# A change to a kernel

A Trainium2 kernel in Tile. Each change is traced through the code before it is run; then its result is given, and at the end why.

## The inputs

From the reference program:

~~~python
kernel_name = 'mk_gps_d1_gnn_r8_cf39e1'
~~~

The reference program's inputs, by name, type and shape:

~~~text
x: float32 [12500, 256]
src: int32 [200000]
dst: int32 [200000]
edge_weight: float32 [200000]
L0_gnn_W: float32 [256, 256]
L0_gnn_b: float32 [256]
L0_mix_Wqkv: float32 [1536, 256]
L0_mix_Wout: float32 [256, 512]
L0_mix_bout: float32 [256]
L0_ffn_gate_w: float32 [256, 8]
L0_ffn_gate_b: float32 [8]
L0_ffn_w1: float32 [8, 256, 1024]
L0_ffn_b1: float32 [8, 1024]
L0_ffn_w2: float32 [8, 1024, 256]
L0_ffn_b2: float32 [8, 256]
~~~

## The kernel

This version passes the check below. Parts that the changes do not touch are left out, as marked.

~~~python
from contextlib import ExitStack
import concourse.bass as bass
import concourse.tile as tile
from concourse import mybir
from concourse.bass import ds
from concourse._compat import with_exitstack
F32 = mybir.dt.float32
F32R = mybir.dt.float32r
BF = mybir.dt.bfloat16
I32 = mybir.dt.int32
AF = mybir.ActivationFunctionType
OP = mybir.AluOpType
AX = mybir.AxisListType
PSUM = bass.MemoryType.PSUM
DRAM = bass.MemoryType.DRAM
Off = bass.IndirectOffsetOnAxis
N, D, NE = 12500, 256, 200000
H, DH = 8, 64
E, F, CAP = 8, 1024, 1954
EPS = 1e-5
B = 125
NB = -(-N // B)
NL = N - (NB - 1) * B
NP = NB * B
R = 128
NT = -(-N // R)
RL = N - (NT - 1) * R
NS = -(-NB // 4) * 4
EB = 125
EC = NE // EB
CT = 16
NCH = EC // CT
RCS = (20, 30, 40, 48)
RC = RCS[-1]
KW = 6
CH = (0, 9, 28, 52, NCH)
TB = (0, 1, 4, 8)
OWN = (15, 16)
SH = 2
# ... lines 40 to 46 stand in the diff
NOJOB = E * ES
RBR = NOJOB + JR
W = 4
WAVES = ((4, 2), (5, 2), (6, 2), (6, 2), (7, 2), (10, 2), (13, 2), (16, 2), (19, 2), (22, 2))
WEND = 8
HOT = 4096.0
BIG = 1.0e6
FMAX = 3.4028234663852886e38
MAGIC = 12582912.0
@with_exitstack
def gps_layer(ctx: ExitStack, tc: tile.TileContext, x, src, dst, ew, gW, gb, Wqkv, Wout, bout,
              gate_w, gate_b, w1, b1, w2, b2, out):
    nc = tc.nc
    V, S, G, T, SY = nc.vector, nc.scalar, nc.gpsimd, nc.tensor, nc.sync
    ctx.enter_context(tc.manual_schedule())
    cst = ctx.enter_context(tc.tile_pool(name="cst", bufs=1))
    dram = ctx.enter_context(tc.tile_pool(name="dram", bufs=1, space=DRAM))
    xn_d = dram.tile([NT * R, D], F32, name="xn_d")
# ... lines 65 to 73 left out
    G.iota(dif, pattern=[[1, 128]], base=0, channel_multiplier=-1)
    ident = cst.tile([128, 128], F32, name="ident")
    V.tensor_scalar(ident, dif, 0.0, None, op0=OP.is_equal)
    anti = cst.tile([128, 128], F32, name="anti")
    G.iota(dif, pattern=[[1, 128]], base=-127, channel_multiplier=1)
    V.tensor_scalar(anti, dif, 0.0, None, op0=OP.is_equal)
    G.iota(dif, pattern=[[1, 128]], base=0, channel_multiplier=-1)
# ... lines 81 to 83 left out
    V.tensor_scalar(lows, dif, 0.0, None, op0=OP.is_gt)
    V.scalar_tensor_tensor(lows, identb, HOT, lows, op0=OP.mult, op1=OP.add)
    lowi = cst.tile([128, 128], BF, name="lowi")
    V.tensor_scalar(lowi, dif, 0.0, None, op0=OP.is_ge)
    onesb = cst.tile([128, 128], BF, name="onesb")
    V.memset(onesb, 1.0)
    iof = cst.tile([128, 128], F32, name="iof")
    G.iota(iof, pattern=[[1, 128]], base=0, channel_multiplier=0, allow_small_or_imprecise_dtypes=True)
    io4 = cst.tile([128, 128, 4], BF, name="io4")
    V.tensor_copy(io4, iof[:, :, None].to_broadcast([128, 128, 4]))
    ut_i = cst.tile([128, CT, CT + 1], I32, name="ut_i")
    G.iota(ut_i, pattern=[[-1, CT], [1, CT + 1]], base=0, channel_multiplier=0)
    U = cst.tile([128, CT, CT + 1], BF, name="U")
    V.tensor_scalar(U, ut_i, 0.0, None, op0=OP.is_gt)
    brow = cst.tile([2, 2, D], F32, name="brow")
    for k, a in enumerate((gb, bout)):
        SY.dma_start(brow[:, k], bcast(a, 2, D))
# ... lines 101 to 106 left out
    V.tensor_tensor(brow[:, 1], brow[:, 0], bh, op=OP.subtract)
    V.tensor_tensor(brow[:, 0], bh, brow[:, 1], op=OP.subtract)
# ... lines 109 to 115 left out
    def split(hi, lo, v):
        S.activation(hi, v, AF.Copy)
        V.tensor_tensor(lo, v, hi, op=OP.subtract)
    def half(lo, h, l, v):
        if lo:
            V.tensor_tensor(l, v, h, op=OP.subtract)
        else:
            S.activation(h, v, AF.Copy)
    HL = ((0, 0), (0, 1), (1, 0))
    def mul3(p, lhs, rhs, first=True, last=True):
        for i, (h, k) in enumerate(HL):
            for c in range(2):
                T.matmul(p, lhs(h, c), rhs(k, c), start=(first and i == 0 and c == 0), stop=(last and i == 2 and c == 1))
    Mw = cst.tile([128, 2, 2, D], F32R, name="Mw")
    ga = ctx.enter_context(tc.tile_pool(name="ga", bufs=2))
    zr = ga.tile([128, 512], F32, name="zr", bufs=1)
    G.memset(zr, 0.0)
    def zero_fill(v):
        v = v.rearrange("a b -> (a b)").rearrange("(p q) -> p q", p=128)
        per = v.shape[1]
        z = zr if v.dtype == F32 else zr.bitcast(v.dtype)
        w = z.shape[1]
        for q in range(0, per, w):
            n = min(per, q + w) - q
            SY.dma_start(v[:, q:q + n], z[:, :n])
# ... lines 141 to 146 left out
    with tc.tile_pool(name="ep0", bufs=1) as ep0:
# ... lines 148 to 150 left out
        SY.dma_start(si, src.rearrange("(p c) -> p c", p=EB))
        SY.dma_start(di, dst.rearrange("(p c) -> p c", p=EB))
        SY.dma_start(wv, ew.rearrange("(p c) -> p c", p=EB))
# ... lines 154 to 157 left out
        V.tensor_scalar(sb, sf, 1.0 / B, -(B - 1) / (2 * B), op0=OP.mult, op1=OP.add)
        V.tensor_scalar(sb, sb, MAGIC, None, op0=OP.add)
        V.tensor_scalar(sb, sb, MAGIC, None, op0=OP.subtract)
        V.tensor_copy(sbh, sb)
        V.scalar_tensor_tensor(kw[:, 2], sb, -float(B), sf, op0=OP.mult, op1=OP.add)
        V.tensor_scalar(dh, di, 7, None, op0=OP.logical_shift_right)
        V.tensor_copy(kw[:, 0], dh)
        V.tensor_scalar(di, di, 127, None, op0=OP.bitwise_and)
        V.tensor_copy(kw[:, 1], di)
        S.activation(kw[:, 3], wv, AF.Copy)
        G.tensor_tensor(wv, wv, kw[:, 3], op=OP.subtract)
        S.activation(kw[:, 4], wv, AF.Copy)
        G.tensor_tensor(wv, wv, kw[:, 4], op=OP.subtract)
        S.activation(kw[:, 5], wv, AF.Copy)
    for _ in zero_fill(L_d):
# ... lines 173 to 177 left out
    G.iota(odd, pattern=[[1, 1]], base=0, channel_multiplier=1)
    V.tensor_scalar(odd, odd, 1, None, op0=OP.bitwise_and)
    V.tensor_scalar(owned, odd, 128.0 * (OWN[1] - OWN[0]), 128.0 * OWN[0], op0=OP.mult, op1=OP.add)
    lbase = cst.tile([NS, 1], F32, name="lbase")
    G.iota(lbase, pattern=[[1, 1]], base=0, channel_multiplier=KW * LROW, allow_small_or_imprecise_dtypes=True)
# ... lines 183 to 197 left out
    now = dict(P=0.0, E=0.0, V=0.0, A=0.0)
# ... lines 199 to 201 left out
    def sort_one(c):
# ... lines 203 to 205 left out
        V.tensor_tensor(d["O"], io4[:EB, None, :NS].to_broadcast([EB, 4, NS, 4]), wide(sbh[:, cs], NS),
                        op=OP.is_equal)
    def sort_hot(c):
        d = C[c]
        d["pf"] = sps.tile([NS, CT + 1], F32, name="pq")
        for t in range(CT):
            T.matmul(d["pf"], d["O"][:, t // 4, :, t % 4], U[:EB, t, :], start=(t == 0), stop=(t == CT - 1))
        d["oi"] = so.tile([NS, 1], I32, name="oi", bufs=6)
        of = so.tile([NS, 1], F32, name="of")
        V.tensor_scalar(of, cnt[:, 0:1], float(LCAP), float(KW), op0=OP.min, op1=OP.mult)
        V.tensor_add(d["oi"], of, lbase)
    def sort_sum(c):
        d = C[c]
        pf = d.pop("pf")
        d["cc"] = so.tile([NS, CT], BF, name="cc")
        S.activation(d["cc"], pf[:, :CT], AF.Copy)
        d["ck"] = so.tile([NS, 4], F32, name="ck")
        S.activation(d["ck"], pf[:, 4::4], AF.Copy)
    def sort_add(c):
        ck = C[c].pop("ck")
        V.tensor_add(cnt[:, 0:1], cnt[:, 0:1], ck[:, 3:4])
        V.tensor_tensor(cnt[:, 1:5], cnt[:, 1:5], ck, op=OP.max)
        if c + 1 in CH[1:len(TB)]:
            V.tensor_scalar(cnt[:, 0:1], cnt[:, 0:1], 128.0 * TB[CH.index(c + 1)], None, op0=OP.max)
    def sort_count(c, g):
        d = C[c]
        pc = d["pc", g] = sps.tile([EB, 4, NS], F32, name="pc")
        T.matmul(pc, lows[:EB, :EB], d["O"][:, g].rearrange("p s t -> p t s"), start=True, stop=False)
        for t in range(4):
            T.matmul(pc[:, t, :], d["cc"][:, 4 * g + t:4 * g + t + 1].to_broadcast([NS, EB]),
                     identb[:NS, :NS], start=False, stop=(t == 3))
    def by_sum(c, g):
        return c >= CH[1] and g < NA
    def sort_mask(c, g):
        d = C[c]
        if g == 0:
            d["rk"] = so.tile([EB, CT], BF, name="rk")
            if NA < 4 or c < CH[1]:
                d["cb"] = so.tile([EB, 4, NS, 4], BF, name="cb")
        pc = d.pop(("pc", g))
        if not by_sum(c, g):
            S.activation(d["cb"][:, g].rearrange("p s t -> p t s"), pc, AF.Relu, bias=nhot[:EB])
# ... lines 248 to 250 left out
        for t in range(4):
            S.activation(junk, pc[:, t], AF.Relu, bias=nhot[:EB], accum_out=d["ra"][:, 4 * g + t:4 * g + t + 1])
    def sort_fold(c):
        d = C[c]
        a = sum(by_sum(c, g) for g in range(4))
        if a < 4:
            cb = d.pop("cb")
            d["f2"] = so.tile([EB, 4, NS // 2, 4], BF, name="f2")
            V.tensor_tensor(d["f2"][:, a:], cb[:, a:, :NS // 2], cb[:, a:, NS // 2:], op=OP.add)
    def sort_rank(c):
        d = C[c]
        a = sum(by_sum(c, g) for g in range(4))
        if a:
            V.tensor_copy(d["rk"][:, :4 * a], d.pop("ra"))
        if a == 4:
            return
        f2 = d.pop("f2")
        f4 = so.tile([EB, 4, NS // 4, 4], BF, name="f4")
        V.tensor_tensor(f4[:, a:], f2[:, a:, :NS // 4], f2[:, a:, NS // 4:], op=OP.add)
        with nc.allow_low_precision("one term of the sum is not zero"):
            V.tensor_reduce(d["rk"].rearrange("p (g t) -> p g t", t=4)[:, a:], f4[:, a:].rearrange("p g s t -> p g t s"),
                            axis=AX.X, op=OP.add)
    def sort_hit(c):
        d = C[c]
        d["R"] = so.tile([EB, 4, RC, 4], BF, name="R")
        V.tensor_tensor(d["R"], io4[:EB, None, :RC].to_broadcast([EB, 4, RC, 4]), wide(d["rk"], RC), op=OP.is_equal)
# ... lines 277 to 282 left out
    def sort_place(c, g):
# ... lines 284 to 286 left out
        for t in range(4):
            T.matmul(d["pm"][:, :, :RCS[g]], d["O"][:, g, :, t], d["Rm", g][:, :, :, t], start=(g == 0 and t == 0),
                     stop=(g == 3 and t == 3), skip_group_check=True)
    def sort_take(c):
        d = C[c]
        d["ms"] = so.tile([NS, RC, KW], BF, name="ms", bufs=3)
        S.activation(d["ms"].rearrange("p r k -> p k r"), d.pop("pm"), AF.Copy)
    def sort_store(c):
        d = C.pop(c)
        G.indirect_dma_start(out=L_d[:, :], out_offset=Off(ap=d["oi"][:, :1], axis=1),
                             in_=d["ms"].rearrange("p a b -> p (a b)"), in_offset=None)
        now["P"] += 1045
# ... lines 299 to 311 left out
    def sort_gen():
        sort_one(0)
        for i in range(NCH + 3):
            for s, st in enumerate(STEPS):
# ... lines 316 to 320 left out
    with tc.tile_pool(name="zp", bufs=2) as zp:
        xg, mv, rs, xn = {}, {}, {}, {}
        XA = 5
        def ln_load(g):
            nb = min(4, NT - g)
            xg[g] = zp.tile([R, 4, D], F32, name="xg", bufs=XA + 1)
            if g + nb < NT:
                SY.dma_start(xg[g][:, :nb], x[g * R:(g + nb) * R].rearrange("(b p) d -> p b d", p=R))
                return
            V.memset(xg[g][:, nb - 1], 0.0)
            if nb > 1:
                SY.dma_start(xg[g][:, :nb - 1], x[g * R:(NT - 1) * R].rearrange("(b p) d -> p b d", p=R))
            SY.dma_start(xg[g][:RL, nb - 1], x[(NT - 1) * R:])
        def ln_stats(g):
# ... lines 335 to 342 left out
            S.activation(rs[g][:, 0, :nb], mv[g][:, :nb, 1], AF.Sqrt, bias=epsc[:R])
        def ln_norm(g):
            nb = min(4, NT - g)
            r = rs.pop(g)
            V.reciprocal(r[:, 0, :nb], r[:, 0, :nb])
            V.scalar_tensor_tensor(r[:, 1, :nb], mv.pop(g)[:, :nb, 0], -1.0, r[:, 0, :nb], op0=OP.mult, op1=OP.mult)
            xn = zp.tile([R, 4, D], F32, name="xn")
            for b in range(nb):
                S.activation(xn[:, b], xg[g][:, b], AF.Identity, bias=r[:, 1, b:b + 1], scale=r[:, 0, b:b + 1])
            xg.pop(g)
            SY.dma_start(xn_d[g * R:(g + nb) * R].rearrange("(b p) d -> p b d", p=R), xn[:, :nb])
# ... lines 354 to 366 left out
        next(zg)
        for a, v in ((wg, gW.rearrange("(a p) c -> p a c", p=128)), (wo, Wout.rearrange("(a p) c -> p a c", p=128)),
                     (Wq, Wqkv[0:512].rearrange("(a p) c -> p a c", p=128)),
                     (wkv, Wqkv[512:1536].rearrange("(a p) c -> p a c", p=128)),
                     (b1r, b1.rearrange("e (f p) -> (e f) p", p=128)), (b2r, b2)):
            SY.dma_start(a, v)
        sdone0 = lns = 0
        for k, _ in sg:
            sdone0 += 1
            if k == CH[1]:
                break
            while lns < 58 * sdone0 / (8 * CH[1]):
                lns += 1
                next(zg, None)
        for _ in zg:
            pass
    at = wcst.enter_context(tc.tile_pool(name="at", bufs=2, side="right"))
# ... lines 384 to 394 stand in the diff
            if c:
                now[k] = max(now[k], now["P"]) + c
    def fits(cost):
        return all(now[k] <= now["P"] + FT for k, c in zip("EVA", cost) if c)
    class Stream:
        def __init__(self, gen):
            self.gen, self.done, self.ready = gen, False, 0
        def step(self):
            c = next(self.gen, "end")
            if c == "end":
                self.done = True
                return False
            if c is None:
                return False
            spend(c)
            self.ready = max([now[k] for k, v in zip("EVA", c) if v] + [now["P"]])
            return True
    def own(k, u):
# ... lines 413 to 421 stand in the diff
            n *= a
        t = ga.tile([128, LE * n], dt, name=name)
        tw = max(own(k, u) for u in range(2))
        t = t[:, :pairs_of(k) * 2 * tw * n]
        v = t.rearrange("p (a u t k) -> p a u t k", u=2, t=tw, k=n) if last else t.rearrange("p (a u t) -> p a u t", u=2, t=tw)
        ml[k, name, q] = v
        return v
    def lists(k, q):
        gp = pairs_of(k)
        ng = min(gp, NB // 2 - q * gp)
        mt = table(k, q, "mt", BF, KW)
        for u in range(2):
            tb = own(k, u)
            lv = bass.AP(tensor=L_d.tensor, offset=L_d.offset + ((2 * q * gp + u) * LROW + TB[k] * 128) * KW,
                         ap=[[KW * tb, 128], [2 * KW * LROW, ng], [1, KW * tb]])
            SY.dma_start(mt[:, :ng, u, :tb].rearrange("p a b c -> p a (b c)"), lv)
    def parts(k, q):
        gp = pairs_of(k)
        ng = min(gp, NB // 2 - q * gp)
        mt = ml[k, "mt", q]
        ds_ = table(k, q, "dst", I32)
        sl = table(k, q, "sl", F32)
        wt = table(k, q, "wt", F32)
        views = [(slice(0, 1), own(k, 0)), (slice(1, 2), own(k, 1))]
        if own(k, 0) == own(k, 1):
            views = [(slice(0, 2), own(k, 0))]
        for u, tb in views:
            entry(mt[:, :ng, u, :tb], ds_[:, :ng, u, :tb], sl[:, :ng, u, :tb], wt[:, :ng, u, :tb])
            spend((0, 600, 0))
    def entry(m, row, pos, w):
        V.scalar_tensor_tensor(row, m[..., 0], 128.0, m[..., 1], op0=OP.mult, op1=OP.add)
        V.tensor_tensor(w, m[..., 3], m[..., 4], op=OP.add)
        V.tensor_copy(pos, m[..., 2])
        V.tensor_tensor(w, w, m[..., 5], op=OP.add)
    def shared_lists():
        for u in range(2):
            ml["sm", u] = ga.tile([128, NB // 2, SH, KW], BF, name=f"sm{u}", bufs=1)
            lv = bass.AP(tensor=L_d.tensor, offset=L_d.offset + (u * LROW + OWN[u] * 128) * KW,
                         ap=[[KW * SH, 128], [2 * KW * LROW, NB // 2], [1, KW * SH]])
            SY.dma_start(ml["sm", u].rearrange("p a b c -> p a (b c)"), lv)
    def shared_parts():
        e = []
        for u in range(2):
            e.append(ga.tile([128, NB // 2, SH, 3], F32, name=f"se{u}", bufs=1))
            entry(ml["sm", u], *(e[u][:, :, :, i] for i in range(3)))
        p = aps.tile([128, NB // 2, SH, 3], F32, name="acc", bufs=2)
        T.matmul(p.rearrange("p a b c -> p (a b c)"), anti, e[1].rearrange("p a b c -> p (a b c)"), start=True, stop=True)
        S.activation(e[1], p, AF.Copy)
        ml["sd"] = ga.tile([128, NB // 2, SH], I32, name="sds", bufs=1)
        V.tensor_tensor(ml["sd"], e[0][:, :, :, 0], e[1][:, :, ::-1, 0], op=OP.add)
        V.tensor_tensor(e[0][:, :, :, 1], e[0][:, :, :, 1], e[1][:, :, ::-1, 1], op=OP.add)
        ml["se"] = e
    def tile_of(k, i):
        l = pair_tiles(k)
        p, r = divmod(i, len(l))
# ... lines 477 to 503 stand in the diff
        return pre.setdefault((k, i), bool(TWICE) and k == len(TB) - 1 and i % TWICE[1] < TWICE[0] and not ag.done
                              and tile_of(k, i)[2] < 2)
    def weigh(k, i, lo):
        if not twice(k, i):
            return
# ... lines 509 to 599 stand in the diff
        cent = wp.tile([128, 128], F32, name="cent")
        V.tensor_copy(cent, ident)
        for h in range(2):
            hs = slice(h * 64, h * 64 + 64)
            V.tensor_scalar(cent[hs, hs], cent[hs, hs], -1.0 / DH, None, op0=OP.add)
        for a in range(8):
            p = aps.tile([128, 2, 128], F32, name="kvp")
            for c in range(2):
                T.matmul(p[:, c, :], wkv[:, a, c * 128:(c + 1) * 128], cent, start=True, stop=True)
            split(WkvT[:, 0, :, a * 128:(a + 1) * 128], WkvT[:, 1, :, a * 128:(a + 1) * 128], p)
            yield (440, 400, 400)
        for a in range(2):
            p = aps.tile([128, 2, 128], F32, name="kvp")
            for c in range(2):
                T.transpose(p[:, c, :], wg[:, a, c * 128:(c + 1) * 128], ident)
            split(WgT[:, 0, :, a * 128:(a + 1) * 128], WgT[:, 1, :, a * 128:(a + 1) * 128], p)
            yield (250, 400, 400)
        for a in range(4):
            p = aps.tile([128, 2, 128], F32, name="kvp")
            for c in range(2):
                T.transpose(p[:, c, :], wo[:, c, a * 128:(a + 1) * 128], ident)
            S.activation(WoT[:, a, :], p.rearrange("p a b -> p (a b)"), AF.Copy)
            yield (250, 0, 400)
        pb = aps.tile([128, 2, 128], F32, name="kvp")
        T.transpose(pb[:, 0, :64], b1r, ident[:64, :64])
        b1t = wp.tile([128, E, F // 128], F32, name="b1t")
        S.activation(b1t.rearrange("p a b -> p (a b)"), pb[:, 0, :64], AF.Copy)
        SY.dma_start(b1_d.rearrange("e p f -> p e f"), b1t)
        b2h = wp.tile([E, 2, D], F32R, name="b2h")
        split(b2h[:, 0], b2h[:, 1], b2r)
        SY.dma_start(b2_d, b2h.bitcast(F32))
        yield (150, 300, 500)
        dots = aps.tile([128, 4, 128], F32, name="dots")
        xa, xt, sq, kv, ss = {}, {}, {}, {}, {}
        def load(b):
            xa[b] = at.tile([R, D], F32, name="xa", bufs=4)
            SY.dma_start(xa[b], xn_d[b * R:(b + 1) * R])
        def wide():
            return "x" in px
        def turn(b):
            p = px[b] = px["x"].tile([128, 2, R], F32, name="py" if b % 2 else "pl") if wide() else aps.tile(
                [128, 2, R], F32, name="kvp")
            a = xa.pop(b)
            for c in range(2):
                T.transpose(p[:, c, :], a[:, c * 128:(c + 1) * 128], ident)
        def high(b):
            xt[b] = at.tile([128, 2, 2, R], F32R, name="axt", bufs=3)
            S.activation(xt[b][:, 0], px[b], AF.Copy)
        def low(b):
            V.tensor_tensor(xt[b][:, 1], px.pop(b), xt[b][:, 0], op=OP.subtract)
            SY.dma_start(xt_d[b], xt[b].rearrange("p h a r -> p (h a r)").bitcast(F32))
        pk = {}
        def project(b, u):
            p = pk[b, u] = (px["x"] if u and wide() else aps).tile([R, 512], F32, name="kvp")
            mul3(p, lambda h, c: xt[b][:, h, c, :], lambda h, c: WkvT[:, h, c, u * 512:(u + 1) * 512])
            if u:
                del xt[b]
        def read(b, u):
            p = pk.pop((b, u))
            if u == 0:
                kv[b] = at.tile([R, 2, 512], F32, name="kv", bufs=3)
                sq[b] = at.tile([R, 16, DH], F32, name="sq")
            S.activation(sq[b][:, u * 8:u * 8 + 8, :].rearrange("p a b -> p (a b)"), p, AF.Square)
            S.activation(kv[b][:, u], p, AF.Copy)
        def var(b):
            ss[b] = at.tile([R, 16], F32, name="ss")
            V.tensor_reduce(ss[b], sq.pop(b), axis=AX.X, op=OP.add)
            V.tensor_scalar(ss[b], ss[b], 1.0 / DH, EPS, op0=OP.mult, op1=OP.add)
            V.tensor_tensor(ss[b][:, :8], ss[b][:, :8], ss[b][:, 8:], op=OP.mult)
        def root(b):
            S.activation(ss[b][:, :8], ss[b][:, :8], AF.Sqrt)
        def scale(b):
            s = ss.pop(b)
# ... lines 673 to 675 left out
        def dot(b):
            k = kv.pop(b)
            for h in range(4):
                hs = slice(h * 128, h * 128 + 128)
                T.matmul(dots[:, h, :], k[:, 0, hs], k[:, 1, hs], start=(b == 0 and h == 0),
                         stop=(b == NT - 1 and h == 3), skip_group_check=True)
# ... lines 682 to 685 left out
        for i in range(-2, NT + 2):
# ... lines 687 to 692 left out
            if is_tile(i - 2):
                scale(i - 2)
# ... lines 695 to 739 left out
        db = at.tile([128, 4, 128], F32, name="sq")
        V.memset(db, 0.0)
        for u in range(2):
            us = slice(u * 64, u * 64 + 64)
            S.activation(db[us, :, us], dots[us, :, us], AF.Copy, scale=1.0 / N)
        Tt = at.tile([128, 4, D], F32, name="kv", bufs=3)
        yield (0, 0, 0)
        for h in range(4):
            p = aps.tile([128, D], F32, name="kvp")
            T.matmul(p, db[:, h, :], Wq[:, h, :], start=True, stop=True)
            S.activation(Tt[:, h, :], p, AF.Copy)
            yield (440, 0, 0)
        for c in range(2):
            p = aps.tile([128, D], F32, name="kvp")
            for h in range(4):
                T.matmul(p, Tt[:, h, c * 128:(c + 1) * 128], WoT[:, h, :], start=(h == 0), stop=(h == 3))
            split(Mw[:, 0, c, :], Mw[:, 1, c, :], p)
            yield (1750, 300, 300)
    ag = Stream(attn_gen())
# ... lines 759 to 778 stand in the diff
    ov = so.tile([NS, 5], F32, name="ov")
    for h in range(4):
        V.tensor_scalar(ov[:, h:h + 1], cnt[:, 1 + h:2 + h], float(RCS[h]), 128.0 * SH + 1, op0=OP.is_gt, op1=OP.mult)
    V.tensor_tensor(ov[:, 4:5], cnt[:, 0:1], owned, op=OP.subtract)
    V.tensor_scalar(ov[:, 4:5], ov[:, 4:5], 0.0, None, op0=OP.max)
    po = sps.tile([5, NS], F32, name="pq")
    T.matmul(po, ov, ident[:NS, :NS], start=True, stop=True)
    ps = so.tile([5, NS // 2], F32, name="ps")
    V.tensor_reduce(ps, po.rearrange("p (a b) -> p a b", b=2), axis=AX.X, op=OP.add)
    o1 = so.tile([5, 1], F32, name="o1")
    V.tensor_reduce(o1, ps, axis=AX.X, op=OP.max)
    po2 = sps.tile([1, 5], F32, name="pq")
    T.matmul(po2, o1, ident[:5, :5], start=True, stop=True)
    o2 = so.tile([1, 1], F32, name="o2")
    V.tensor_reduce(o2, po2, axis=AX.X, op=OP.max)
    bad = cst.tile([1, 1], I32, name="bad")
# ... lines 795 to 797 left out
    with tc.If(badv > 0):
        with tc.tile_pool(name="fb", bufs=1) as fb, tc.tile_pool(name="fbp", bufs=1, space=PSUM) as fbp:
            for v in (L_d, h_d):
                for _ in zero_fill(v):
                    pass
            with tc.For_i(0, EC) as i:
# ... lines 804 to 806 left out
                for t, a in ((s_i, src), (d_i, dst), (w_i, ew)):
                    SY.dma_start(t, a.rearrange("(c p) -> c p", p=EB)[ds(i, 1), :].rearrange("c p -> p c"))
                m = fb.tile([EB, D], F32, name="m")
                G.indirect_dma_start(out=m, out_offset=None, in_=xn_d[:, :], in_offset=Off(ap=d_i[:, :1], axis=0))
# ... lines 811 to 814 left out
                T.matmul(pe, s_f.to_broadcast([EB, EB]), ident[:EB, :EB], start=True, stop=True)
                eq = fb.tile([EB, EB], F32, name="eq")
                V.tensor_scalar(eq, pe, s_f, None, op0=OP.is_equal)
                pq = fbp.tile([EB, D], F32, name="pq")
                T.matmul(pq, eq, m, start=True, stop=True)
# ... lines 820 to 823 left out
                V.tensor_reduce(du, low, axis=AX.X, op=OP.add)
# ... lines 825 to 828 left out
                G.indirect_dma_start(out=cur, out_offset=None, in_=h_d[:, :], in_offset=Off(ap=s_i[:, :1], axis=0))
                V.tensor_add(cur, cur, pq)
                G.indirect_dma_start(out=h_d[:, :], out_offset=Off(ap=w_x[:, :1], axis=0), in_=cur, in_offset=None,
                                     bounds_check=N - 1, oob_is_err=False)
    rp = ctx.enter_context(tc.tile_pool(name="rp", bufs=2))
# ... lines 834 to 836 left out
    SY.dma_start(gwt, gate_w.rearrange("(a p) e -> p a e", p=128))
    gbt = rp.tile([128, E], F32, name="gbt", bufs=1)
    SY.dma_start(gbt, bcast(gate_b, 128, E))
    rev = rp.tile([128, E], F32, name="rev", bufs=1)
    V.tensor_scalar(rev, iof[:, :E], -1.0, float(E), op0=OP.mult, op1=OP.add)
    lim = rp.tile([128, E], F32, name="lim", bufs=1)
    V.tensor_scalar(lim, iof[:, :E], float(ES), float(CAP), op0=OP.mult, op1=OP.add)
    base = rp.tile([128, E], F32, name="base", bufs=1)
    V.tensor_scalar(base, iof[:, :E], float(ES), -1.0, op0=OP.mult, op1=OP.add)
    tok = rp.tile([128, 1], F32, name="tok", bufs=1)
    G.iota(tok, pattern=[[1, 1]], base=1, channel_multiplier=1, allow_small_or_imprecise_dtypes=True)
    there = rp.tile([128, 1], F32, name="there", bufs=1)
    V.tensor_scalar(there, tok, float(RL), None, op0=OP.is_le)
    RG = 4
    NG = -(-NT // RG)
    A = {}
# ... lines 853 to 862 left out
    def load_rows(i, k):
        v = h_d if k == "h" else x
        e = A[k, i] = rp.tile([R, 2, D], F32, name=k)
        if 2 * i + 2 < NT:
            SY.dma_start(e, v[2 * i * R:(2 * i + 2) * R].rearrange("(b p) d -> p b d", p=R))
            return
        V.memset(e[:, 1], 0.0)
        SY.dma_start(e[:, 0], v[2 * i * R:(2 * i + 1) * R])
        SY.dma_start(e[:RL, 1], v[(2 * i + 1) * R:N])
    def load_turned(i):
        A["xt", i] = rp.tile([128, 2, 2, 2, R], F32R, name="xt")
        SY.dma_start(A["xt", i].rearrange("p b h a r -> p b (h a r)").bitcast(F32),
                     xt_d[2 * i:2 * i + 2].rearrange("b p f -> p b f"))
    def turn_h(i):
        h = A.pop(("h", i))
        p = A["ph", i] = cps.tile([128, 2, 2, R], F32, name="pl")
        for b in range(2):
            for c in range(2):
                T.transpose(p[:, b, c, :], h[:, b, c * 128:(c + 1) * 128], ident)
# ... lines 882 to 885 left out
    def mix(i, b):
        if b == 0:
            A["py", i] = cps.tile([R, 2, D], F32, name="py")
        py = A["py", i]
# ... lines 890 to 892 left out
        T.matmul(py[:, b], ones2[:, :R], bhl, start=False, stop=True)
    def stat(i):
# ... lines 895 to 898 left out
        V.tensor_tensor(row[:, j:j + 2, :D], A.pop(("py", i)), A.pop(("e", i)), op=OP.add)
# ... lines 900 to 904 left out
        if j + 2 == nr(q):
            n = nr(q)
            A["rs", q] = rp.tile([R, RG], F32, name="rrs")
            S.activation(A["rs", q][:, :n], row[:, :n, D + 1], AF.Sqrt, bias=epsc[:R])
    def keep_rows(q):
        row, n = A["row", q], nr(q)
        if q == NG - 1:
            n -= 1
            SY.dma_start(out[(NT - 1) * R:], row[:RL, n, :D])
        SY.dma_start(out[q * RG * R:(q * RG + n) * R].rearrange("(b p) d -> p b d", p=R), row[:, :n, :D])
    def norm(q):
        rs, row = A.pop(("rs", q)), A["row", q]
# ... lines 917 to 919 left out
        for j in range(n):
            V.tensor_scalar(nrm[:, j], row[:, j, :D], row[:, j, D:D + 1], row[:, j, D + 1:D + 2],
                            op0=OP.subtract, op1=OP.mult)
    def turn(i):
        q, j = i // 2, i % 2 * 2
        p = A["pt", i] = aps.tile([128, 2, 2, R], F32, name="dots")
        for b in range(2):
            for c in range(2):
                T.transpose(p[:, b, c, :], A["nrm", q][:, j + b, c * 128:(c + 1) * 128], ident)
    def turned(i):
        A["lt", i] = rp.tile([128, 2, 2, R], F32, name="lt", bufs=1)
        S.activation(A["lt", i], A.pop(("pt", i)), AF.Copy)
    def logit(i):
        pl = A["pl", i] = aps.tile([R, 2, E], F32, name="dots")
        lt = A.pop(("lt", i))
        for b in range(2):
            for c in range(2):
                T.matmul(pl[:, b], lt[:, b, c, :], gwt[:, c, :], start=(c == 0), stop=(c == 1))
    def bias(i):
# ... lines 939 to 943 left out
        V.tensor_tensor(A["lg", q][:, j:j + 2], A.pop(("pl", i)), bce(gbt)[:, :2], op=OP.add)
    def soft(q):
        lg = A["lg", q]
        mx = rp.tile([R, RG], F32, name="mx")
        V.tensor_reduce(mx, lg, axis=AX.X, op=OP.max)
        V.tensor_tensor(lg, lg, bc(mx), op=OP.subtract)
        S.activation(lg, lg, AF.Exp)
    def pick(q):
        lg, row = A.pop(("lg", q)), A["row", q]
# ... lines 953 to 955 left out
        V.tensor_reduce(sm, lg, axis=AX.X, op=OP.add)
        V.reciprocal(sm, sm)
        V.tensor_tensor(lg, lg, bc(sm), op=OP.mult)
        V.tensor_reduce(pr, lg, axis=AX.X, op=OP.max)
        V.tensor_tensor(t3, lg, bc(pr), op=OP.is_equal)
        V.tensor_tensor(t3, t3, bce(rev), op=OP.mult)
        V.tensor_reduce(sm, t3, axis=AX.X, op=OP.max)
        oh = A["oh", q] = rp.tile([R, RG, E], F32, name="oh", bufs=3)
        V.tensor_tensor(oh, bce(rev), bc(sm), op=OP.is_equal)
# ... lines 965 to 972 left out
    def place(q):
        ohb = A.pop(("ohb", q))
        pp = A["pp", q] = aps.tile([R, RG + 1, E], F32, name="dots")
        T.matmul(pp, lowi[:R, :R], ohb[:, RG:], start=True, stop=False)
        for d in range(1, RG + 1):
            T.matmul(pp, onesb[:R, :R], ohb[:, RG - d:2 * RG + 1 - d], start=False, stop=(d == RG))
    def slot(q):
        pp, oh, row = A.pop(("pp", q)), A.pop(("oh", q)), A["row", q]
# ... lines 981 to 985 left out
        V.tensor_tensor(t3, t3, oh, op=OP.mult)
        V.tensor_reduce(s, t3, axis=AX.X, op=OP.add)
        V.tensor_tensor(t3, oh, bce(lim), op=OP.mult)
        V.tensor_reduce(e_, t3, axis=AX.X, op=OP.add)
        V.tensor_tensor(e_, s, e_, op=OP.is_ge)
        si = A["si", q] = rp.tile([R, RG], I32, name="rsi", bufs=3)
        V.scalar_tensor_tensor(si, e_, BIG, s, op0=OP.mult, op1=OP.add)
# ... lines 993 to 996 left out
    def send(q, j):
        if not (0 <= q < NG and j < nr(q)):
            return
        G.indirect_dma_start(out=rb_d[:, :], out_offset=Off(ap=A["si", q][:, j:j + 1], axis=0),
                             in_=A["row", q][:, j], in_offset=None, bounds_check=NOJOB - 1, oob_is_err=False)
        now["P"] += 1045
        if j == nr(q) - 1:
            del A["si", q], A["row", q]
            sent[0] = q + 1
            when[q] = now["P"]
# ... lines 1007 to 1009 left out
    def row_gen():
        def ready(i):
            return kept[0] * B >= min(N, 2 * (i + 1) * R) or kept[0] == NB
        asked = {}
        def ask(i):
            if i < npair and i not in asked and ready(i):
                load_rows(i, "h")
                asked[i] = now["P"]
# ... lines 1018 to 1023 left out
        for i in range(npair):
            while not ask(i):
                yield None
            while now["P"] < asked[i] + 5000:
# ... lines 1028 to 1041 left out
            while q >= 4 and not (q - 4 in when and when[q - 4] + LAG <= now["P"]):
# ... lines 1043 to 1045 left out
            if i % 2 or i == npair - 1:
                while q > fed[0] + 1:
# ... lines 1048 to 1054 left out
    def route_gen():
        for q in range(NG):
            while normed[0] <= q:
# ... lines 1058 to 1077 left out
            due[0] = max(due[0], now["P"] + (4000 if kept[0] < NB else 1500))
    done = rp.tile([1, E], F32, name="done", bufs=1)
    V.memset(done, 0.0)
    incl = rp.tile([1, E, E], F32, name="incl", bufs=1)
    V.tensor_tensor(incl, iof[:1, :E, None].to_broadcast([1, E, E]), iof[:1, None, :E].to_broadcast([1, E, E]),
                    op=OP.is_ge)
    est = rp.tile([1, E], F32, name="est", bufs=1)
    V.tensor_scalar(est, iof[:1, :E], float(ES), -1.0, op0=OP.mult, op1=OP.add)
    def todo(counts, last):
        av, fl = rp.tile([1, E], F32, name="av"), rp.tile([1, E], F32, name="fl")
        V.tensor_tensor(av, counts, est, op=OP.subtract)
# ... lines 1089 to 1094 left out
        V.tensor_scalar(av, av, MAGIC, None, op0=OP.add)
        V.scalar_tensor_tensor(av, av, MAGIC, done, op0=OP.subtract, op1=OP.subtract)
        return av
    def choose(counts, n, last):
# ... lines 1099 to 1105 left out
        V.tensor_reduce(pr, x3, axis=AX.X, op=OP.add)
        jj = iof[:1, :W]
        V.tensor_tensor(cm, pr[:, None, :].to_broadcast([1, W, E]), jj[:, :, None].to_broadcast([1, W, E]), op=OP.is_le)
        V.tensor_reduce(ej, cm, axis=AX.X, op=OP.add)
        V.tensor_tensor(w3, cm, pr[:, None, :].to_broadcast([1, W, E]), op=OP.mult)
        V.tensor_reduce(tj, w3, axis=AX.X, op=OP.max)
        V.tensor_tensor(w3, ej[:, :, None].to_broadcast([1, W, E]), iof[:1, None, :E].to_broadcast([1, W, E]), op=OP.is_equal)
        V.tensor_tensor(w3, w3, done[:, None, :].to_broadcast([1, W, E]), op=OP.mult)
        V.tensor_reduce(dj, w3, axis=AX.X, op=OP.add)
        V.tensor_tensor(dj, dj, tj, op=OP.subtract)
        V.tensor_tensor(dj, dj, jj, op=OP.add)
        job = rp.tile([1, 2, W], I32, name="job", bufs=3)
        V.tensor_scalar(tj, ej, float(ES), None, op0=OP.mult)
        V.scalar_tensor_tensor(tj, dj, float(JR), tj, op0=OP.mult, op1=OP.add)
        V.tensor_scalar(job[:, 0], tj, float(NOJOB), None, op0=OP.min)
        V.tensor_scalar(job[:, 1], ej, float(E - 1), None, op0=OP.min)
        V.tensor_tensor(pr, pr, av, op=OP.subtract)
        V.tensor_scalar(pr, pr, -1.0, float(n), op0=OP.mult, op1=OP.add)
        V.tensor_scalar(pr, pr, 0.0, None, op0=OP.max)
        V.tensor_tensor(pr, pr, av, op=OP.min)
        V.tensor_tensor(done, done, pr, op=OP.add)
# ... lines 1127 to 1130 left out
    def job_load(n, job, k):
# ... lines 1132 to 1135 left out
        SY.dma_start(rt, rb_d[ds(rv, JR)].rearrange("(a p) c -> p a c", p=128))
        b1t = xp.tile([128, 8], F32, name="b1t", bufs=3)
        SY.dma_start(b1t, b1_d[ds(ev, 1)].rearrange("e p f -> p (e f)"))
        b2t = xp.tile([2, D], F32R, name="b2t", bufs=3)
        SY.dma_start(b2t.bitcast(F32), b2_d[ds(ev, 1)].rearrange("e h d -> (e h) d"))
        JB[n] = dict(rt=rt, ev=ev, b1=b1t, b2=b2t)
    def w_load(n, k, p):
        j = JB[n]
        t = j["ws", k, p] = fx["pool"].tile([128, 2, 256], F32, name="ws", bufs=7)
        if k == 1:
            SY.dma_start(t, w1[ds(j["ev"], 1), :, p * 256:p * 256 + 256].rearrange("e (a p) f -> p (e a) f", p=128))
        else:
            SY.dma_start(t, w2[ds(j["ev"], 1), p * 256:p * 256 + 256].rearrange("e (a p) d -> p (e a) d", p=128))
# ... lines 1149 to 1153 left out
    def job_norm(n):
# ... lines 1155 to 1157 left out
        for i in range(2):
            V.tensor_scalar(nrm[:, i], rt[:, i, :D], rt[:, i, D:D + 1], rt[:, i, D + 1:D + 2],
                            op0=OP.subtract, op1=OP.mult)
    def job_turn(n):
# ... lines 1162 to 1164 left out
        for i in range(2):
            for c in range(2):
                T.transpose(p[:, c, i, :], j["nrm"][:, i, c * 128:(c + 1) * 128], ident)
# ... lines 1168 to 1170 left out
    def job_up(n, p):
# ... lines 1172 to 1174 left out
        j["ph", p] = ph = (cps if p % 2 else aps).tile([128, 2, JR], F32, name="kvp")
# ... lines 1176 to 1178 left out
    def h_part(n, p, lo):
        j = JB[n]
        fs = slice(2 * p, 2 * p + 2)
        if not lo:
            hf = j["hf", p] = fx["pool"].tile([128, 2, JR], F32, name="hf", bufs=3)
            for u in range(2):
                S.activation(hf[:, u], j["ph", p][:, u], AF.Relu, bias=j["b1"][:, 2 * p + u:2 * p + u + 1])
        half(lo, j["h"][:, 0, fs], j["h"][:, 1, fs], j["hf", p])
    def job_down(n, p):
        j = JB[n]
        if p == 0:
            j["py"] = cps.tile([128, 2, D], F32, name="jy")
        for i in range(2):
            if p == 0:
                T.matmul(j["py"][:, i], ones2, j["b2"], start=(i == 0), stop=False, skip_group_check=True)
            for f in (2 * p, 2 * p + 1):
                for h, w in HL:
                    T.matmul(j["py"][:, i], j["h"][:, h, f, i * 128:i * 128 + 128], j["wh", 2, p][:, w, f - 2 * p, :], start=False,
                             stop=(p == 3 and i == 1 and f == 7 and (h, w) == HL[-1]), skip_group_check=True)
    def y_part(n):
        j = JB[n]
        j["y"] = fx["pool"].tile([128, 2, D], F32, name="y", bufs=1)
        for i in range(2):
            S.activation(j["y"][:, i], j["py"][:, i], AF.Copy, scale=j["rt"][:, i, D + 2:D + 3])
    def job_out(n, i, eng):
# ... lines 1204 to 1206 left out
        if i == 0:
# ... lines 1208 to 1214 left out
            V.tensor_scalar(ti, rt[:, :, D + 3], 0.0, BIG, op0=OP.is_equal, op1=OP.mult)
# ... lines 1216 to 1219 left out
        V.tensor_scalar(fin, y, 0.0, 0.0, op0=OP.mult, op1=OP.is_equal)
        V.copy_predicated(u, fin, y)
        V.tensor_tensor(u, u, rt[:, :, :D], op=OP.add)
    def job_put(n, i):
        j = JB[n]
        G.indirect_dma_start(out=out, out_offset=Off(ap=j["tj"][:, i:i + 1], axis=0), in_=j["u"][:, i], in_offset=None,
                             bounds_check=N - 1, oob_is_err=False)
        now["P"] += 1045
        if i:
            del JB[n]
    def jobs(n0, n1, load, alone):
        def helped(n):
            return is_job(n) and alone <= n < n1 - 1
        def is_job(n):
            return n0 <= n < n1
        def w_parts(t):
            n, s = divmod(t, 8)
            l = []
            if s >= 4:
                l.append((n + 1, 1, s - 4))
            if s >= 5:
                l.append((n + 1, 2, s - 5))
            if s == 0:
                l.append((n, 2, 3))
            return [w for w in l if is_job(w[0])]
        while not load(n0):
            yield None
        yield (0, 0, 0)
        for t in range(8 * n0 - 12, 8 * n1 + 5):
            n, s = divmod(t, 8)
# ... lines 1250 to 1258 left out
            m, r = divmod(t - 2, 8)
# ... lines 1260 to 1264 left out
            if s == 1 and is_job(m):
                job_out(m, 0, G if helped(m) else V)
# ... lines 1267 to 1273 left out
            m, r = divmod(t - 1, 8)
# ... lines 1275 to 1284 left out
            for m, k, p in w_parts(t + 3):
                while not load(m):
# ... lines 1287 to 1290 left out
    for _, n in WAVES:
        first.append(first[-1] + n)
# ... lines 1293 to 1312 left out
    streams = [Stream(f()) for f in (row_gen, route_gen, job_gen)]
    def work(limit):
        n = 0
        while n < limit and fits((1, 1, 1)):
            n += 1
            if not ag.done:
                if ag.ready > now["P"] + SA:
                    return
                ag.step()
                continue
            if "pool" not in fx:
                if not gh:
                    wcst.close()
                    fx["stack"] = ctx.enter_context(ExitStack())
                    fx["pool"] = fx["stack"].enter_context(tc.tile_pool(name="xp", bufs=2, side="right"))
                continue
# ... lines 1329 to 1342 stand in the diff
        work(4)
    av = todo(base[:1], True)
    nl = rp.tile([1, 1], F32, name="nl")
    V.tensor_reduce(nl, av, axis=AX.X, op=OP.add)
    V.tensor_scalar(nl, nl, 1.0 / W, (W - 1) / (2.0 * W), op0=OP.mult, op1=OP.add)
    V.tensor_scalar(nl, nl, MAGIC, None, op0=OP.add)
    nw = rp.tile([1, 1], I32, name="nw")
    V.tensor_scalar(nw, nl, MAGIC, None, op0=OP.subtract)
    nv = nc.values_load(nw[0:1, 0:1], min_val=0, max_val=E * (CAP // JR + 1) // W)
    with tc.For_i(0, nv):
        wave = choose(base[:1], W, True)
        def load(n):
            if n not in JB:
                job_load(n, wave, n)
            return True
        for _ in jobs(0, W, load, 0):
# ... lines 1359 to 1361 left out
def kernel(**inputs):
# ... lines 1363 to 1367 left out
    for name in _INS:
        a = np.ascontiguousarray(inputs[name])
        arrays[f"in_{name}_dram"] = a
        args.append(nc.dram_tensor(f"in_{name}_dram", a.shape, mybir.dt.from_np(a.dtype), kind="ExternalInput").ap())
    args.append(nc.dram_tensor("out_0_dram", (N, D), F32, kind="ExternalOutput").ap())
# ... lines 1373 to 1376 left out
~~~

## The check

Each version is built for the chip and then run in the instruction-level simulator with its race detector on. The run must end, and the outputs must be finite and agree with the reference within bounds. A version can fail by a data race, a semaphore race, a deadlock, NaN or inf, wrong values, a read of memory that it has not written, or a refusal by the build. The simulator fills memory that was never written with NaN and refuses most reads of bytes that still belong to an earlier tile. Tile gives a tile its slot at its first write; tiles of one tag take their slots in the order in which the code first writes them, while other ready work may be reordered; a deadlock over slots is found when the kernel is built.

## Change 1, to the kernel above

~~~diff
--- before.py
+++ after.py
@@ -40,7 +40,7 @@
 LCAP = (max(OWN) + SH) * 128
 LROW = LCAP + RC
 LRR = -(-NS * LROW // (64 * RC)) * 64 * RC
-GP = 6
+GP = 5
 RW = D + 4
 ES = 2048
 JR = 256
@@ -384,11 +384,12 @@
     aps = ctx.enter_context(tc.tile_pool(name="aps", bufs=1, space=PSUM))
     ml, gt, gh, sel, acc, old = {}, {}, {}, {}, {}, {}
     pre = {}
-    REP, SL, FT = 1, 500, 2500
+    SL, SR, SJ, FT = 500, 500, 2500, 2500
     SA, SB = 2500, 700
     TWICE = (1, 2)
     HI, LO = 4, 3
     LEAD = 10
+    EARLY = 30
     KT = 4
     def spend(cost):
         for k, c in zip("EVA", cost):
@@ -413,9 +414,9 @@
         return (TB[k + 1] if k + 1 < len(TB) else OWN[u]) - TB[k]
     def pair_tiles(k):
         return [(u, t) for u in range(2) for t in range(own(k, u))] + [(2, t) for t in range(SH) if k + 1 == len(TB)]
-    LE = GP * 2 * max(OWN[u] - TB[-1] for u in range(2))
+    LE = 2 * GP * max(own(k, u) for k in range(len(TB)) for u in range(2))
     def pairs_of(k):
-        return min(2 * GP, LE // (2 * max(own(k, u) for u in range(2))))
+        return max(n for n in (GP, 2 * GP, 5 * GP) if 2 * n * max(own(k, u) for u in range(2)) <= LE or n == GP)
     def table(k, q, name, dt, *last):
         n = 1
         for a in last:
@@ -477,27 +478,27 @@
         return (*divmod(p, pairs_of(k)), *l[r])
     def fetch(k, i):
         q, j, u, t = tile_of(k, i)
-        gt[i] = ga.tile([128, D], F32, name="g", bufs=LEAD + 2)
+        gt[k, i] = ga.tile([128, D], F32, name="g", bufs=LEAD + 2)
         ix = ml[k, "dst", q][:, j, u, t:t + 1] if u < 2 else ml["sd"][:, q * pairs_of(k) + j, t:t + 1]
-        G.indirect_dma_start(out=gt[i], out_offset=None, in_=xn_d[:, :], in_offset=Off(ap=ix, axis=0))
+        G.indirect_dma_start(out=gt[k, i], out_offset=None, in_=xn_d[:, :], in_offset=Off(ap=ix, axis=0))
         now["P"] = max(now["P"], now["E"] - 8000, now["V"] - 8000) + 1045
     def select(k, i):
         q, j, u, t = tile_of(k, i)
         if u == 2:
             p = q * pairs_of(k) + j
             for v in range(2):
-                sel[i, v] = ga.tile([128, B], F32, name="s1", bufs=16)
-                V.tensor_scalar(sel[i, v], iof[:, :B], ml["se"][0][:, p, t, 1:2],
+                sel[k, i, v] = ga.tile([128, B], F32, name="s1", bufs=16)
+                V.tensor_scalar(sel[k, i, v], iof[:, :B], ml["se"][0][:, p, t, 1:2],
                                 ml["se"][v][:, p, SH - 1 - t if v else t, 2:3], op0=OP.is_equal, op1=OP.mult)
             spend((0, 500, 0))
             return
         sl = ml[k, "sl", q][:, j, u, t:t + 1]
         if twice(k, i):
-            sel[i] = ga.tile([128, B], F32R, name="s1", bufs=16)
-            V.tensor_scalar(sel[i], iof[:, :B], sl, None, op0=OP.is_equal)
+            sel[k, i] = ga.tile([128, B], F32R, name="s1", bufs=16)
+            V.tensor_scalar(sel[k, i], iof[:, :B], sl, None, op0=OP.is_equal)
         else:
-            sel[i] = ga.tile([128, B], F32, name="s1", bufs=16)
-            V.tensor_scalar(sel[i], iof[:, :B], sl, ml[k, "wt", q][:, j, u, t:t + 1],
+            sel[k, i] = ga.tile([128, B], F32, name="s1", bufs=16)
+            V.tensor_scalar(sel[k, i], iof[:, :B], sl, ml[k, "wt", q][:, j, u, t:t + 1],
                             op0=OP.is_equal, op1=OP.mult)
         spend((0, 250, 0))
     def twice(k, i):
@@ -509,91 +510,88 @@
         q, j, u, t = tile_of(k, i)
         w = ml[k, "wt", q][:, j, u, t:t + 1]
         if not lo:
-            gh[i] = at.tile([128, 2, D], F32R, name="gh", bufs=6)
-            S.activation(gh[i][:, 0], gt[i], AF.Copy, scale=w)
+            gh[k, i] = at.tile([128, 2, D], F32R, name="gh", bufs=6)
+            S.activation(gh[k, i][:, 0], gt[k, i], AF.Copy, scale=w)
             spend((0, 0, 380))
         else:
-            V.scalar_tensor_tensor(gh[i][:, 1], gt.pop(i), w, gh[i][:, 0], op0=OP.mult, op1=OP.subtract)
+            V.scalar_tensor_tensor(gh[k, i][:, 1], gt.pop((k, i)), w, gh[k, i][:, 0], op0=OP.mult, op1=OP.subtract)
             spend((0, 340, 0))
     def rows_of(v, p):
         n = min(2, NB - 2 * p)
         return v[2 * p * B:(2 * p + n) * B].rearrange("(b r) d -> r b d", r=B), n
     def load_old(k, p):
         if k and 2 * p < NB:
-            old[p] = ga.tile([B, 2, D], F32, name="old")
+            old[k, p] = ga.tile([B, 2, D], F32, name="old")
             v, n = rows_of(h_d, p)
-            SY.dma_start(old[p][:, :n], v)
+            SY.dma_start(old[k, p][:, :n], v)
     def keep(k, p):
         v, n = rows_of(h_d, p)
         e = ga.tile([B, 2, D], F32, name="new")
-        a = acc.pop(p)
+        a = acc.pop((k, p))
         if k:
-            V.tensor_tensor(e[:, :n], a[:, :n], old.pop(p)[:, :n], op=OP.add)
+            V.tensor_tensor(e[:, :n], a[:, :n], old.pop((k, p))[:, :n], op=OP.add)
             spend((0, 600, 0))
         else:
             S.activation(e[:, :n], a[:, :n], AF.Copy)
             spend((0, 0, 550))
         SY.dma_start(v, e[:, :n])
-    def gather(k, beside):
-        pt = pair_tiles(k)
-        n = len(pt)
-        nt = NB // 2 * n
-        gp = pairs_of(k)
-        per = gp * n
-        lists(k, 0)
-        parts(k, 0)
-        load_old(k, 0)
-        if k + 1 == len(TB):
-            shared_lists()
-        for i in range(LEAD):
-            fetch(k, i)
-        for i in range(5):
-            select(k, i)
-        for i in range(HI):
-            weigh(k, i, False)
-        for i in range(LO):
-            weigh(k, i, True)
-        if k + 1 == len(TB):
-            shared_parts()
-        for i in range(nt):
-            q, r = divmod(i, per)
-            if (q + 1) * gp < NB // 2:
-                if r == per - LEAD - 14:
-                    lists(k, q + 1)
-                if r == per - LEAD - 2:
-                    parts(k, q + 1)
-            if i + LEAD < nt:
-                fetch(k, i + LEAD)
-            if i + 5 < nt:
-                select(k, i + 5)
+    def gather(ks, beside):
+        seq = [(k, i) for k in ks for i in range(NB // 2 * len(pair_tiles(k)))]
+        nt = len(seq)
+        at_tile = {}
+        g = 0
+        for k in ks:
+            n = len(pair_tiles(k)) * pairs_of(k)
+            for q in range(-(-NB // 2 // pairs_of(k))):
+                at_tile.setdefault(max(0, g - LEAD - 14), []).append((lists, k, q))
+                at_tile.setdefault(max(0, g - LEAD - 2), []).append((parts, k, q))
+                g += n
+            g = sum(a <= k for a, _ in seq)
+        def ahead(g):
+            for f, *a in at_tile.pop(g, ()):
+                f(*a)
+            for n, f, *a in ((LEAD, fetch), (5, select), (HI, weigh, False), (LO, weigh, True)):
+                for h in range(g + n if g else 0, g + n + 1):
+                    if h < nt:
+                        f(*seq[h], *a)
+        load_old(ks[0], 0)
+        for g, (k, i) in enumerate(seq):
+            if g == 0 and k + 1 == len(TB):
+                shared_lists()
+            ahead(g)
+            if g == 0 and k + 1 == len(TB):
+                shared_parts()
+            pt = pair_tiles(k)
+            n = len(pt)
             p, t = divmod(i, n)
-            if t == min(n - 2, KT) + 1:
-                load_old(k, p + 1)
             if t == 0:
-                acc[p] = aps.tile([B, 2, D], F32, name="acc", bufs=2)
-            if i + HI < nt:
-                weigh(k, i + HI, False)
-            if i + LO < nt:
-                weigh(k, i + LO, True)
+                acc[k, p] = aps.tile([B, 2, D], F32, name="acc", bufs=2)
             u = pt[t][0]
+            a = acc[k, p]
             if twice(k, i):
                 for v in range(2):
-                    T.matmul(acc[p][:, u], sel[i], gh[i][:, v], start=(t == 0 and v == 0), stop=(t == n - 1 and v == 1),
+                    T.matmul(a[:, u], sel[k, i], gh[k, i][:, v], start=(t == 0 and v == 0), stop=(t == n - 1 and v == 1),
                              skip_group_check=True)
-                del sel[i], gh[i]
+                del sel[k, i], gh[k, i]
                 spend((220, 0, 0))
             elif u == 2:
                 for v in range(2):
-                    T.matmul(acc[p][:, v], sel.pop((i, v)), gt[i], start=False, stop=(t == n - 1 and v == 1),
+                    T.matmul(a[:, v], sel.pop((k, i, v)), gt[k, i], start=False, stop=(t == n - 1 and v == 1),
                              skip_group_check=True)
-                del gt[i]
+                del gt[k, i]
                 spend((860, 0, 0))
             else:
-                T.matmul(acc[p][:, u], sel.pop(i), gt.pop(i), start=(t == 0), stop=(t == n - 1), skip_group_check=True)
+                T.matmul(a[:, u], sel.pop((k, i)), gt.pop((k, i)), start=(t == 0), stop=(t == n - 1), skip_group_check=True)
                 spend((430, 0, 0))
-            if t == min(n - 2, KT) and p:
-                keep(k, p - 1)
-            beside(i, nt)
+            if t == min(n - 2, KT):
+                e = (k, p - 1) if p else (k - 1, NB // 2 - 1)
+                if e in acc:
+                    keep(*e)
+            if t == min(n - 2, KT) + 1:
+                e = (k, p + 1) if p + 1 < NB // 2 else (k + 1, 0)
+                if e[0] in ks:
+                    load_old(*e)
+            beside(k, i, g, nt)
         keep(k, NB // 2 - 1)
     px = {}
     def attn_gen():
@@ -759,20 +757,22 @@
     zrg = zero_fill(rb_d)
     for a in now:
         now[a] = 0.0
-    left = [8 * (CH[k + 1] + 2) + 5 for k in range(len(TB))]
     sdone = [sdone0]
-    def beside_sort(k, i, n):
-        if i % 3 == 0:
+    goal = [(0, sdone0)]
+    for k in range(len(TB) - 1):
+        goal.append((goal[-1][0] + NB // 2 * len(pair_tiles(k)), 8 * (CH[k + 2] + 2) + 5))
+    goal = [(max(0, g - EARLY), n) for g, n in goal]
+    def beside_sort(k, i, g, n):
+        if g % 3 == 0:
             next(zrg, None)
-        w0, w1 = left[k], left[k + 1]
-        while sdone[0] < w0 + (w1 - w0) * (i + 1) / n:
+        (g0, n0), (g1, n1) = next(((a, b) for a, b in zip(goal, goal[1:]) if g < b[0]), (goal[-1], goal[-1]))
+        while sdone[0] < (n0 + (n1 - n0) * (g + 1 - g0) / (g1 - g0) if g1 > g0 else n1):
             sdone[0] += 1
             spend(next(sg, (0, (0, 0, 0)))[1])
         while not ag.done and ag.ready <= now["P"] + SB and fits((1, 1, 1)):
             if not ag.step():
                 break
-    for k in range(len(TB) - 1):
-        gather(k, lambda i, n: beside_sort(k, i, n))
+    gather(range(len(TB) - 1), beside_sort)
     for g in (sg, zrg):
         for _ in g:
             pass
@@ -1329,14 +1329,14 @@
             if sends and now["P"] >= due[0]:
                 send(*sends.pop(0))
                 due[0] = now["P"] + (3000 if kept[0] < NB else 0)
-            for g in streams * REP:
-                if not g.done and g.ready <= now["P"] + SL and fits((1, 1, 1)):
+            for g, slack in zip(streams, (SL, SR, SJ)):
+                if not g.done and g.ready <= now["P"] + slack and fits((1, 1, 1)):
                     g.step()
             return
-    def beside_second(i, n):
+    def beside_second(k, i, g, n):
         kept[0] = max(0, (i - KT) // len(pair_tiles(len(TB) - 1)) * 2)
         work(4)
-    gather(len(TB) - 1, beside_second)
+    gather((len(TB) - 1,), beside_second)
     kept[0] = NB
     while sends or not all(g.done for g in streams):
         now["P"] += 1045
~~~

### Trace

1. The diff, hunk by hunk.
   - `GP` goes from 6 to 5.
   - `REP` is dropped, `SR`, `SJ` and `EARLY = 30` are added.
   - `LE` and `pairs_of` change: tags `mt`, `dst`, `sl`, `wt`.
   - `gt`, `sel`, `gh`, `old`, `acc` are keyed by `(k, i)` or `(k, p)`: tags `g`, `s1`, `gh`, `old`, `acc` (the last in PSUM).
   - `gather` takes several parts, with `at_tile` and `ahead`; the places of `keep` and `load_old` move.
   - `goal` replaces `left`: the sort's pace against reads of `L_d`.
   - The work streams get separate slacks, and the last gather is called with `(len(TB) - 1,)`.

2. Table sizes. `own` is 1, 3, 4 for parts 0, 1, 2 and 7/8 for part 3, so `LE` = 2·5·8 = 80 (before: 6·2·8 = 96). `pairs_of`: part 0 gives 25 (50 ≤ 80), part 1 gives 10 (60; 25 would need 150), part 2 gives 10 (80, exact), part 3 gives 5 (80). Each divides 50, so the groups number 2, 5, 5, 10. `-(-NB // 2 // 25)` is 2. The slice `t[:, :pairs_of(k) * 2 * tw * n]` stays inside `LE * n`. The tiles shrink, so no space sum is needed. The largest list DMA in part 0 has 128·25 runs over 16 engines, about 200 each, far under the 65,535 limit in the Trainium skill's "DMA: Bandwidth & Descriptors".

3. Does each group's table exist before its first fetch? Tiles per pair are 2, 6, 8, so `seq` has 100 + 300 + 400 = 800 entries. Part 0: q=0 has both calls at key 0, `lists` appended first; q=1 has lists at 26, parts at 38, first fetch (h=50) at g=40. Part 1 starts at `g = sum(a <= k ...)` = 100: lists 76, parts 88, fetch of 100 at g=90, select at 95. Part 2 starts at 400: lists 376, parts 388, fetch at 390. Part 3 alone: groups of 85, lists at 61, parts at 73, fetch of 85 at g=75. `ahead` runs the table calls before the fetches. Each table is written under the key that is read.

4. Slots of the tables, two per tag. `parts(1,0)` at 88 takes the `dst`/`sl`/`wt` slots of (0,0), whose last fetch (tile 49) was emitted at 39 and last select at 44. `parts(1,1)` at 148 takes those of (0,1), last fetched at 89 and selected at 94. `mt` of (1,0) at 76 replaces (0,0), read by parts at 0. In part 3, `parts(3,1)` at 73 replaces a table of part 2, fully emitted. No allocation waits for a read that comes later.

5. Are the rows of `L_d` final when a list of the next part is read early? This is what merging puts at stake. The goals less `EARLY` are (0, sdone0), (70, 8·30+5 = 245), (370, 8·54+5 = 437), (770, 8·102+5 = 821). At g=69 the expression is n0 + (245−n0)·70/70 = 245, so the first target is met before `ahead(76)`. At g=369 it is 437, before `ahead(376)`. These are the step counts `left[1]` and `left[2]`, which stood at the former calls of `gather(1)` and `gather(2)`. The step bodies' yields are left out, but the count required is unchanged, and `8 * (CH + 2) + 5` is two iterations plus five steps beyond the boundary chunk.
   Later scatters do not go back: `sort_add` raises `cnt` to 128·TB at chunks 9, 28, 52, and stores start at `cnt`, so part 1's rows 128..511 get nothing from later chunks. Scatter and list read touch one tracked DRAM tile, which orders them. After 770 the `next` falls back to `(goal[-1], goal[-1])`, `g1 > g0` is false and n1 is used, so nothing divides by zero. Part 3 is read only after `sg` is drained.

6. Lookahead counts. At g=0 `range(0, n + 1)` gives fetches 0..10, selects 0..5, high halves 0..4, low halves 0..3; afterwards one each per tile. Live `g` tiles: at most 11 of 12. `gh`: at most 5 of 6. `s1`: at most 7 or 8 of 16, since a shared tile takes two. Each weigh follows its fetch, and in `weigh` `gt.pop((k, i))` happens only for tiles with `twice`, whose matmul reads `gh`. In part 3 the first shared tile is t=15, fetched at g=5 and selected at g=10; `shared_parts` at g=0 has written `sd` and `se`.

7. `acc`, two slots. Part 0: at t=0 pair p is allocated, then `keep(0, p-1)`. At the seam g=100, (0,49) and (1,0) are live, (0,48) was kept at g=98. `keep(0,49)` comes at part 1's t=4 through `e in acc`, before (1,1) is allocated. At g=404 `keep(1,49)` does the same. The final `keep(2,49)` uses the loop's last k. In part 3 at p=0, `(2,49)` is absent, so no second keep. `shared_parts` takes an `acc` tile before (3,0), its reader emitted at once.

8. `old` and `h_d`. `load_old(1,0)` at g=99 reads the rows `keep(0,0)` stored at g=2. `load_old(2,0)` at g=399 reads what `keep(1,0)` stored at part 1's p=1, t=4. The old tile (1,49) is then live with (2,0): two slots, because (1,48) was consumed at t=4 of pair 49. `keep(1,49)` frees one before `load_old(2,1)` at t=5. Rows of pair 49 are stored at 404, read near the end of part 2. Part 3 loads (3,0) after `keep(2,49)`. For p=49 there, `e[0]` = 4 is not in `ks`. Every reload follows its store, with a tracked dependency on the DRAM tile.

9. PSUM flags. Within a bank the second half u=1 starts with `start` false in the one-pass branch, and `t == 0` still raises it on the pair's first matmul, with its stop on the last. Only keys changed. This matches the Trainium skill's "PSUM — Partial Sum Buffer": the group's first matmul clears the bits, the other half then overwrites.

10. Could `wcst.close()` happen with a selected double tile not yet weighed? Double tiles are even i with u<2. If g+5 is double, g+1 and g+3 are even too; only t=15 and 16 are shared, adjacent, so one of the two is in `gh` and `if not gh` holds the pool open. The early and late distances are those of the former code.

11. Slack 2500 for the job stream lets it step sooner. Its gates on loads are in left-out lines. What is printed shows `fits` still guarding in `work`; job tiles `kvp` and `jy` are private to jobs once attention is done, while row and route use `pl`, `py`, `dots`. `job_turn`'s tag is left out, so that one cannot be settled. `kept[0]` uses local i; at i=17p+4 it gives 2p, just after `keep(3, p-1)`.

12. Weighing. No fault was found. The riskiest new access is `lists(1,0)` at g=76 while the sort still runs; the `goal` entry at 70 closes it with a margin of six tiles. The remaining doubt is the shifted interleaving of jobs. The forecast is that the run completes with agreeing outputs.

Verdict before the run: it passes the check (chance of passing: 85 in 100).

### Result

The version passed the check.

## Why change 1 passed

A near version deadlocked:

~~~text
DeadlockException: Deadlock detected!
Tile wt_4731 (needed by I-4733, InstTensorTensor from kernel.py::454) is waiting for a slot of tag 'wt' (without tag= or offset=, a tile's tag is its name) of pool 'ga' (bufs=2); all of that tag's slots are held by wt_4018, wt_4635.
Tile kvp_4799 (needed by I-4800, InstMatmult from kernel.py::606) is waiting for a slot of tag 'kvp' (without tag= or offset=, a tile's tag is its name) of pool 'aps' (bufs=1); all of that tag's slots are held by kvp_4762.
[cut]
~~~

From that version to this one:

~~~diff
--- before.py
+++ after.py
@@ -41,5 +41,5 @@
 LROW = LCAP + RC
 LRR = -(-NS * LROW // (64 * RC)) * 64 * RC
-GP = 6
+GP = 5
 RW = D + 4
 ES = 2048
@@ -415,7 +415,7 @@
     def pair_tiles(k):
         return [(u, t) for u in range(2) for t in range(own(k, u))] + [(2, t) for t in range(SH) if k + 1 == len(TB)]
-    LE = GP * 2 * max(OWN[u] - TB[-1] for u in range(2))
+    LE = 2 * GP * max(own(k, u) for k in range(len(TB)) for u in range(2))
     def pairs_of(k):
-        return min(2 * GP, LE // (2 * max(own(k, u) for u in range(2))))
+        return max(n for n in (GP, 2 * GP, 5 * GP) if 2 * n * max(own(k, u) for u in range(2)) <= LE or n == GP)
     def table(k, q, name, dt, *last):
         n = 1
~~~

The easiest place to break was the two slots of `wt` and `sl` at a seam between merged parts. `parts` of a new group is issued 12 tiles ahead, `select` only 5 ahead, so the table two groups back must already be read out.

In the near version `LE` is 96 and `min(2 * GP, ...)` gives 12 pairs for part 0. Fifty pairs make groups starting at tiles 0, 24, 48, 72 and 96, the last only four tiles long. `parts(0, 4)` falls at g=84 and `parts(1, 0)` at g=88. The latter needs a third `wt` while the table of tiles 72 to 95 still awaits the selects of 93, 94 and 95, written later on the same Vector queue. The message shows this shape: a `wt` needed by a tensor-tensor, both slots held. That the holders are groups 3 and 4 of part 0 is likely, as it names no groups. The `kvp` wait is likely a consequence.

Here `(GP, 2 * GP, 5 * GP)` with `GP = 5` gives 25, 10, 10 and 5 pairs, all dividing 50, so no short group exists. At g=88 the slot taken is that of tiles 0 to 49, last selected at g=44.

On a chip. No chip run of this version is shown, and a pass in the simulator leaves that open.

The trace in hindsight. The forecast was right. Steps 2 and 4 decided it: "Each divides 50", then `parts(1,0)` at 88 against a last select at 44. They hold on recount, though step 12 ranked the early `L_d` read as the riskiest access and the slot seam went unnamed there. Step 11 rests on left-out lines for the job stream's gates, and step 5 on left-out yields of the sort. The pass settles both doubts for the simulator only: the shifted interleaving met no deadlock or wrong value there.

To carry over. When separate loops are merged under `tc.manual_schedule()` and tables with two slots per tag are prefetched across the seam, compute the length of the last, partial group and check that the table two groups back has had its last read issued before the next one is first written.
